# Layer-norm reciprocal root through Ln and Exp on the scalar engine, with the first block's adjacency exponentials moved ahead of layer 2

A Trainium2 kernel in raw Bass, reviewed for correctness before it was run.

## The reference

~~~python
import numpy as np
import jax
import jax.numpy as jnp
def _softmax(x, axis=-1):
    return jax.nn.softmax(x, axis=axis)
def _gelu(x):
    return jax.nn.gelu(x, approximate=True)
def _silu(x):
    return jax.nn.silu(x)
def _sigmoid(x):
    return jax.nn.sigmoid(x)
def _layernorm(x, axis=-1, eps=1e-5):
    m = jnp.mean(x, axis=axis, keepdims=True)
    v = jnp.var(x, axis=axis, keepdims=True)
    return (x - m) / jnp.sqrt(v + eps)
def _scatter_add(tgt, idx, src, axis=0):
    return tgt.at[idx].add(src)
def _segment_sum(src, seg, n):
    return jax.ops.segment_sum(src, seg, n)
kernel_name = 'mk_adj_preln_d2_adj_512_ac8174'
def setup_inputs(seed: int = 0):
    np.random.seed(seed)
    _w = jnp.asarray
    def _rec_inputs():
        import jax
        import jax.numpy as jnp
        _gk = jax.random.key(seed)
        x = -0.0002928 + 1 * jax.random.normal(jax.random.fold_in(_gk, 1), (3327, 512), jnp.float32)
        _a = jax.random.bernoulli(jax.random.fold_in(_gk, 2), 0.00961827, (3327, 3327))
        _a = jnp.logical_or(_a, jnp.eye(3327, dtype=bool))
        _af = _a.astype(jnp.float32)
        adj = _af
        return x, adj
    x, adj = _rec_inputs()
    def _L0_gnn_setup():
        import jax, jax.numpy as jnp
        import numpy as np
        N = 8192
        F_IN = 512
        F_OUT = 512
        DENSITY = 0.01
        key = jax.random.key(seed)
        k_x, k_adj, k_w, k_b = jax.random.split(key, 4)
        input_features = jax.random.normal(k_x, (N, F_IN), dtype=jnp.float32)
        adj = (jax.random.uniform(k_adj, (N, N)) < DENSITY).astype(jnp.float32)
        idx = jnp.arange(N)
        adj = adj.at[idx, idx].set(1.0)
        W = jax.random.normal(k_w, (F_IN, F_OUT), dtype=jnp.float32) / np.sqrt(F_IN)
        b = jax.random.normal(k_b, (F_OUT,), dtype=jnp.float32) * 0.01
        return {'input_features': input_features, 'adj': adj, 'W': W, 'b': b}
    _L0_gnn_all = _L0_gnn_setup()
    _L0_gnn_in = {k: v for k, v in _L0_gnn_all.items() if k in ('W', 'b', )}
    del _L0_gnn_all
    def _L1_gnn_setup():
        import jax, jax.numpy as jnp
        import numpy as np
        N_HEADS = 4
        N_HIDDEN = 512
        SLOPE = 0.01
        NEG = -1000000000.0
        key = jax.random.key(seed)
        k1, k2, k3, k4 = jax.random.split(key, 4)
        N, F_IN = (8192, 512)
        h = jax.random.normal(k1, (N, F_IN), dtype=jnp.float32)
        W = jax.random.normal(k2, (F_IN, N_HIDDEN * N_HEADS), dtype=jnp.float32) * 0.05
        a = jax.random.normal(k3, (N_HEADS, 2 * N_HIDDEN, 1), dtype=jnp.float32) * 0.05
        adj_mat = jnp.where(jax.random.uniform(k4, (N, N)) < 0.01, 0.0, NEG).astype(jnp.float32)
        return {'h': h, 'adj_mat': adj_mat, 'W': W, 'a': a}
    _L1_gnn_all = _L1_gnn_setup()
    _L1_gnn_in = {k: v for k, v in _L1_gnn_all.items() if k in ('W', 'a', )}
    del _L1_gnn_all
    return {
        "x": x,
        "adj": adj,
        "L0_gnn_W": _L0_gnn_in["W"],
        "L0_gnn_b": _L0_gnn_in["b"],
        "L1_gnn_W": _L1_gnn_in["W"],
        "L1_gnn_a": _L1_gnn_in["a"],
    }
def reference(x, adj, L0_gnn_W, L0_gnn_b, L1_gnn_W, L1_gnn_a):
    import jax
    import jax.numpy as jnp
    def _L0_gnn_ref(input_features, adj, W, b):
        import jax, jax.numpy as jnp
        import numpy as np
        N = 8192
        F_IN = 512
        F_OUT = 512
        DENSITY = 0.01
        A = (adj != 0).astype(input_features.dtype)
        hidden = input_features @ W + b
        deg = jnp.sum(A, axis=0)
        return A @ hidden / deg[:, None]
    def _L1_gnn_ref(h, adj_mat, W, a):
        import jax, jax.numpy as jnp
        import numpy as np
        N_HEADS = 4
        N_HIDDEN = 512
        SLOPE = 0.01
        NEG = -1000000000.0
        N = h.shape[0]
        ht = (h @ W).reshape(N, N_HEADS, N_HIDDEN).transpose(1, 0, 2)
        a_src = a[:, :N_HIDDEN, 0]
        a_dst = a[:, N_HIDDEN:, 0]
        src = jnp.einsum('hnd,hd->hn', ht, a_src)
        dst = jnp.einsum('hnd,hd->hn', ht, a_dst)
        e = jax.nn.leaky_relu(src[:, :, None] + dst[:, None, :], SLOPE) + adj_mat[None]
        att = jax.nn.softmax(e, axis=-1)
        h_prime = jnp.einsum('hij,hjd->hid', att, ht)
        return h_prime.mean(axis=0)
    h = jnp.maximum(_layernorm(x, axis=-1), 0.0)
    x = x + _L0_gnn_ref(h, adj, L0_gnn_W, L0_gnn_b)
    h = jnp.maximum(_layernorm(x, axis=-1), 0.0)
    x = x + _L1_gnn_ref(h, adj, L1_gnn_W, L1_gnn_a)
    return x
_drawn_inputs = setup_inputs
def setup_inputs(seed=0):
    import zlib
    import numpy as np
    out = dict(_drawn_inputs(seed))
    spreads = {}
    factors = {'L0_gnn_b': 6.089, 'L1_gnn_a': 5.031}
    for name, (base, spread) in spreads.items():
        noise = np.random.default_rng([zlib.crc32(name.encode()), seed]).standard_normal(out[name].shape)
        drawn = base * np.exp(spread * noise) if base else spread * noise
        out[name] = jnp.asarray(drawn.astype(out[name].dtype))
    for name, factor in factors.items():
        out[name] = (out[name] * factor).astype(out[name].dtype)
    return out
~~~

## The kernel before

This version passed the check below.

Parts that the change does not touch are left out, as marked.

~~~python
import math
from contextlib import ExitStack
import concourse.bass as bass
from concourse import mybir
F32 = mybir.dt.float32
F16 = mybir.dt.float16
ALU = mybir.AluOpType
ACT = mybir.ActivationFunctionType
AX_X = mybir.AxisListType.X
RMAX = bass.bass_isa.ReduceOp.max
N = 3327
P = 128
NT = (N + P - 1) // P
NP = NT * P
LASTP = N - (NT - 1) * P
LAST16 = LASTP - LASTP % 16
D = 512
KT = D // P
H = 4
PAIRS = NT // 2
BW = 512
NB = (NP + BW - 1) // BW
FULL = NP // BW
LASTW = NP - FULL * BW
IT = BW // P
EPS = 1e-5
SLOPE = 0.01
HS = 2.0 ** 11
PS = 2.0 ** 15
ZS = 2.0 ** -27
WS = 2.0 ** 15
SH = 2.0 ** -17
COEF0 = 1.0 / (SH * HS * WS)
RS = 2.0 ** -5
COEF = RS / (ZS * HS * WS * H)
TINY = 1e-30
ADJ_RING = 4
A_RING = 11
A_MORE = 4
A_GROW = 58
ROW_SLOT = 10
T_RING = 3
HL_RING = 3
def width(b):
    return BW if not isinstance(b, int) or b < FULL else LASTW
def gnn_kernel(nc, x, adjT, W0, b0, W1, a1, out):
    x1_dram = nc.dram_tensor("x1_dram", (NP, D), F32, kind="Internal").ap()
    max_dram = nc.dram_tensor("max_dram", (NP,), F32, kind="Internal").ap()
    c_dram = nc.dram_tensor("c_dram", (H, NP), F32, kind="Internal").ap()
# ... lines 50 to 52 left out
    with ExitStack() as ctx:
        def sb(name, size, dt):
            return ctx.enter_context(nc.sbuf_tensor(name, [P, size], dt))
        def sem(name):
            return ctx.enter_context(nc.semaphore(name))
# ... lines 58 to 100 left out
        z16 = z_reg[:].rearrange("p (s k i) -> p s k i", s=2, k=KT)
        t_ring = t_reg[:].rearrange("p (s u d) -> p s u d", s=3, u=2)
        hl_ring = hl_reg[:].rearrange("p (r s u i) -> p r s u i", r=HL_RING, s=2, u=2)
        p_acc = ao_reg[:, 0:4 * BW].rearrange("p (a u i) -> p a u i", a=2, u=2)
        acc16 = p_acc[:, :, 1].bitcast(F16).rearrange("p a (s i) -> p a s i", s=2)
# ... lines 106 to 115 left out
        mv = sb("mv", NT * 2, F32)
        ve = sb("ve", NT, F32)
        sd = sb("sd", NT, F32)
        y0 = sb("y0", NT, F32)
        y1 = sb("y1", NT, F32)
        rs = sb("rs", NT, F32)
# ... lines 122 to 164 left out
        ev4 = ev.rearrange("p (q h t) -> p q h t", q=2, h=H)
        vv4 = vv[:].rearrange("p (q h t) -> p q h t", q=3, h=H)
        cc3 = rows_c[:].rearrange("p (h t) -> p h t", h=H)
        z_ps = ctx.enter_context(nc.psum_tensor("z_ps", [P, KT, 512], F32))
        o_ps = ctx.enter_context(nc.psum_tensor("o_ps", [P, 3, 512], F32))
        c_ps = ctx.enter_context(nc.psum_tensor("c_ps", [P, 512], F32))
        sc_ps = c_ps[:, 0:NT * 4 * H].rearrange("p (t s r) -> p t s r", t=NT, s=2)
        o16 = o_ps[:].bitcast(F16)
        s_var = sem("s_var")
        s_sqrt = sem("s_sqrt")
        s_ln = sem("s_ln")
        dve_step = sem("dve_step")
        steps = [0]
        def link(dve, ins):
            steps[0] += 1
            ins.then_inc(dve_step, 1)
            dve.wait_ge(dve_step, steps[0])
        def ln_variances(dve, t0, t1, written, n_written, count, n_count):
            dve.wait_ge(written, n_written)
            for t in range(t0, t1):
                nc.vector.bn_aggr(mv3[:, t], bst3[:, t]).then_inc(count, 1)
            dve.wait_ge(count, n_count)
            nc.vector.tensor_scalar(ve[:, t0:t1], mv3[:, t0:t1, 1], EPS, None, ALU.add).then_inc(s_var, 1)
        def ln_scalars(dve, t0, t1, group):
            c = slice(t0, t1)
            dve.wait_ge(s_sqrt, group + 1)
            link(dve, nc.vector.reciprocal(y0[:, c], sd[:, c]))
            link(dve, nc.vector.tensor_tensor(y1[:, c], y0[:, c], y0[:, c], ALU.mult))
            link(dve, nc.vector.scalar_tensor_tensor(out=y1[:, c], in0=y1[:, c], scalar=-0.5 * HS, in1=ve[:, c],
                                                     op0=ALU.mult, op1=ALU.mult))
            link(dve, nc.vector.scalar_tensor_tensor(out=rs[:, c], in0=y1[:, c], scalar=1.5 * HS, in1=y0[:, c],
                                                     op0=ALU.add, op1=ALU.mult))
            nc.vector.scalar_tensor_tensor(out=nb[:, c], in0=mv3[:, c, 0], scalar=-1.0, in1=rs[:, c],
                                           op0=ALU.mult, op1=ALU.mult).then_inc(s_ln, 1)
        def ln_sqrt(act, t0, t1, group):
            act.wait_ge(s_var, group + 1)
            nc.scalar.activation(sd[:, t0:t1], ve[:, t0:t1], ACT.Sqrt).then_inc(s_sqrt, 1)
        order = [FULL] + list(range(FULL))
        NA = NB * PAIRS
        LAST0 = NA - PAIRS
        groups0 = [(0, 2), (2, 4), (4, 6), (6, 8), (8, 12), (12, 18), (18, NT)]
        BIAS_PE = 12
        L0 = order[-1] * IT
        groups1 = [(t, t + IT) for t in range(0, L0, IT)] + [(FULL * IT, NT), (L0, L0 + 2),
                                                             (L0 + 2, L0 + 3), (L0 + 3, L0 + 4)]
        groups_mx = [(t, min(t + IT, NT)) for t in range(0, NT, IT)]
        tiles1 = [t for t0, t1 in groups1 for t in range(t0, t1)]
        pairs1 = [t // 2 for t in tiles1[::2]]
        NG0, NG1 = len(groups0), len(groups1)
        EARLY = 4
        def stats_at(t):
            return 2 + t // 2 if t < 20 else t - 8
        def group_at(c):
            return stats_at(groups0[c][1] - 1)
        def tiles_of(c):
            return sum(t1 - t0 for t0, t1 in groups1[:c])
        def o_count(n):
            return sum(width(b) // P for b in order[:n])
# ... lines 223 to 234 left out
        def acc0(n, it):
            if n % 2 == 0:
                return z_ps[:, it]
            return o_ps[:, it] if it < 3 else c_ps[:]
        x_in = [sem(f"x_in{c}") for c in range(NG0)]
        x_first = sem("x_first")
        w0_in = [sem(f"w0_in{k}") for k in range(KT)]
# ... lines 242 to 321 left out
        def load_c(sp, b, h):
            W = width(b)
            sp.dma_start(c_bc[:, h, 0:W], c_dram[h, bass.ds(b * BW, W)].partition_broadcast(P)
                         ).then_inc(c_in[h], 16)
        def load_max(sp, b):
            W = width(b)
            sp.dma_start(max_bc[:, 0:W], max_dram[bass.ds(b * BW, W)].partition_broadcast(P)).then_inc(mb_in, 16)
        def load_e(sp, b, p):
            W = width(b)
# ... lines 331 to 338 left out
        SPLIT_STEP = 4
        LATE_T = 2
        LN1_AT = [5 + 2 * m for m in range(NT - 1 - LATE_T)]
        LATE_SPLIT = PAIRS - IT // 2
        EARLY_N = 4
        early_max = [FULL, 0, 1, 2]
        late_max = [3, 4, 5]
        LATE_MAX_AT = [4, 17, 27]
        MR_AT = 36
        MAX_PE = EARLY_N * PAIRS + 5
        MAX_DVE = MAX_PE + A_RING + A_MORE
        SUM_G = LAST0 + 2
        BACK_G = SUM_G + 8
# ... lines 352 to 357 left out
        t1_ready = sem("t1_ready")
        p_ready = sem("p_ready")
        acc_done = sem("acc_done")
        hi_ready = sem("hi_ready")
        lo_ready = sem("lo_ready")
        hl_free = sem("hl_free")
        z_bank = sem("z_bank")
        z_hi = sem("z_hi")
# ... lines 366 to 368 left out
        acc_lo = sem("acc_lo")
        rs_ps = sem("rs_ps")
        rs_sb = sem("rs_sb")
        rinv_done = sem("rinv_done")
        o_done = sem("o_done")
        o_out = sem("o_out")
        rest_st = sem("rest_st")
        LOOP0, LOOP1 = 5, PAIRS - 2
        E_PRE = LOOP0 + 2
        E_PRE0 = 3
        E_LATE = PAIRS - LOOP1
        assert LOOP1 - LOOP0 + (LOOP1 - LOOP0 + 1) == PAIRS
        def seg_next(b, h):
            return (b, h + 1) if h < H - 1 else ((b + 1, 0) if not isinstance(b, int) or b < FULL else None)
        def o_before(b, h):
            if isinstance(b, int) and b == FULL:
                return FULL * H * IT + h * (LASTW // P)
            return (b * H + h) * IT
        def e_of(b, h, p):
# ... lines 388 to 398 left out
            with eng.Fori(first, FULL - 1) as b:
                body(b)
            body(FULL - 1)
            body(FULL)
        def exp_e(act, b, p):
            W = width(b)
            act.wait_ge(e_sub, b * NT + p * 2 + 2)
            e = e_blk[:, bass.ds(p * 2, 2), 0:W]
            nc.scalar.activation(e, e, ACT.Exp).then_inc(e_ready, 1)
        def subtract_max(dve, b, p):
            W = width(b)
            if isinstance(b, int) and b == 0 and isinstance(p, int):
                dve.wait_ge(e_in[p], 16)
                dve.wait_ge(mb_in, 16)
            else:
                dve.wait_ge(e_here, b * PAIRS + p + 1)
            for u in range(2):
                e = e_blk[:, p * 2 + u, 0:W]
                nc.vector.tensor_tensor(e, e, max_bc[:, 0:W], ALU.subtract).then_inc(e_sub, 1)
        def layer2_sync(sp):
            def store(b):
                sp.wait_ge(o_out, (b + 1) * H * IT + 2 if not isinstance(b, int) or b < FULL
                           else FULL * H * IT + H * LASTW // P + 1)
                if isinstance(b, int) and b == FULL:
                    r0, r1 = FULL * BW, FULL * BW + P
                    sp.dma_start(out[r0:r1, :], out_acc[:, 0]).then_inc(out_st, 16)
# ... lines 425 to 431 left out
            def body(b):
                if not isinstance(b, int) or b < FULL:
                    nxt = b + 1
                    for h in range(H - 1):
                        sp.wait_ge(p_ready, (b * H + h + 1) * NT)
                        load_c(sp, nxt, h)
                    sp.wait_ge(e_sub, (b + 1) * NT)
                    load_max(sp, nxt)
                    for p in range(PAIRS):
                        sp.wait_ge(p_ready, (b * H + H - 1) * NT + 2 * p + 2)
                        load_e(sp, nxt, p)
                    sp.wait_ge(p_ready, (b + 1) * H * NT)
                    load_c(sp, nxt, H - 1)
                store(b)
# ... lines 446 to 452 left out
        def layer2_gpsimd(pool):
# ... lines 454 to 458 left out
            def add_halves(b, h):
                W = width(b)
                pool.wait_ge(acc_done, (b * H + h + 1) * PAIRS + T_RING)
                nc.gpsimd.tensor_tensor(p_acc[:, h % 2, 0, 0:W], p_acc[:, h % 2, 0, 0:W], p_acc[:, h % 2, 1, 0:W],
                                        ALU.add).then_inc(acc_sum, 1)
# ... lines 464 to 474 left out
        def layer2_scalar(act, c_first, c_rows, high1_one):
            def t1(b, h, p):
                W = width(b)
# ... lines 478 to 484 left out
                    elif p == 1:
                        act.wait_ge(c0_sb, 1)
                elif isinstance(p, int) and p == 0:
                    act.wait_ge(c_in[h], (b + (h > 0)) * 16)
                act.wait_ge(acc_done, g + 1)
                for u in range(2):
                    nc.scalar.activation(t_ring[:, g % T_RING, u, 0:W], row, ACT.Relu,
                                         bias=vv4[:, 2, h, bass.ds(p * 2 + u, 1)],
                                         scale=vv4[:, 1, h, bass.ds(p * 2 + u, 1)]).then_inc(t1_ready, 1)
            def step(b, h, p, after=None):
                W = width(b)
                g = (b * H + h) * PAIRS + p
                after = after or ((b, h, p + 1) if not isinstance(p, int) or p < PAIRS - 1 else None)
                if after:
                    t1(*after)
                if e_of(b, h, p):
                    exp_e(act, *e_of(b, h, p))
                act.wait_ge(hl_free, g + 1)
                act.wait_ge(p_ready, g * 2 + 2)
                nc.scalar.activation(hl_ring[:, g % HL_RING, 0, :, 0:W], t_ring[:, g % T_RING, :, 0:W],
                                     ACT.Copy).then_inc(hi_ready, 1)
            def evacuate(b, h):
                W = width(b)
                q = b * H + h
                act.wait_ge(o_done, o_before(b, h) + 1)
                for k in range(KT):
                    if k < KT - 1:
                        act.wait_ge(z_bank, q * (KT - 1) + k + 1)
                    else:
                        act.wait_ge(hl_free, (q + 1) * PAIRS + HL_RING)
                    nc.scalar.activation(z16[:, 0, k, 0:W], z_ps[:, k, 0:W], ACT.Copy,
                                         scale=ZS).then_inc(z_hi, 1)
                act.wait_ge(acc_sum, q + 1)
                nc.scalar.activation(acc16[:, h % 2, 0, 0:W], p_acc[:, h % 2, 0, 0:W], ACT.Copy,
                                     scale=RS).then_inc(acc_hi, 1)
            def segment(b, h):
                nxt = seg_next(b, h)
                for p in range(2, LOOP0):
                    step(b, h, p)
                    if isinstance(b, int) and b == 0 and h == 0:
                        exp_e(act, 0, E_PRE0 + p - 1)
                        if p == 2:
                            high1_one(1)
                with act.Fori(LOOP0, LOOP1) as p:
                    step(b, h, p)
                for p in range(LOOP1, PAIRS - 1):
                    step(b, h, p)
                step(b, h, PAIRS - 1, after=nxt and (*nxt, 0))
                if nxt:
                    for p in range(2):
                        step(*nxt, p)
                evacuate(b, h)
            t1(0, 0, 0)
            exp_e(act, 0, 1)
            for u in range(2):
                act.wait_ge(p_ready, u + 1)
                nc.scalar.activation(hl_ring[:, 0, 0, u], t_ring[:, 0, u],
                                     ACT.Copy).then_inc(f_hi if u == 0 else hi_ready, 1)
            c_first()
            t1(0, 0, 1)
            step(0, 0, 1)
            exp_e(act, 0, 2)
            exp_e(act, 0, 3)
            c_rows()
            def body(b):
                for h in range(H):
                    segment(b, h)
            blocks(act, body, first=1)
            r1 = FULL * BW + P
            for c in range(2):
                cols = slice(c * D // 2, (c + 1) * D // 2)
                act.wait_ge(o_out, FULL * H * IT + H * LASTW // P + 2 + c)
                nc.scalar.dma_start(out[r1 + LAST16:N, cols], out_acc[LAST16:LASTP, 1, cols]).then_inc(rest_st, 16)
            act.wait_ge(rest_st, 32)
        def layer2_vector(dve, split1_one):
            def lo_part(b, h, p):
                W = width(b)
                g = (b * H + h) * PAIRS + p
                dve.wait_ge(hi_ready, g + 1)
                nc.vector.tensor_tensor(hl_ring[:, g % HL_RING, 1, :, 0:W], t_ring[:, g % T_RING, :, 0:W],
                                        hl_ring[:, g % HL_RING, 0, :, 0:W], ALU.subtract).then_inc(lo_ready, 1)
            def accumulate(b, h, p):
                W = width(b)
                q = b * H + h
                g = q * PAIRS + p
                tp = t_ring[:, g % T_RING, :, 0:W]
                acc = p_acc[:, h % 2, :, 0:W]
                if isinstance(p, int) and p == 0:
                    dve.wait_ge(rs_ps, q + 1)
                    nc.vector.tensor_scalar(acc, tp, 1.0, None, ALU.mult).then_inc(acc_done, 1)
                else:
                    dve.wait_ge(acc_done, g + T_RING)
                    nc.vector.tensor_tensor(acc, acc, tp, ALU.add).then_inc(acc_done, 1)
            def step(b, h, p, before=None, lone=False):
                W = width(b)
# ... lines 580 to 584 left out
                for u in range(2):
                    dve.wait_ge(t1_ready, g * 2 + u + 1)
                    tu = t_ring[:, g % T_RING, u, 0:W]
                    nc.vector.scalar_tensor_tensor(out=tu, in0=tu, scalar=vv4[:, 0, h, bass.ds(p * 2 + u, 1)],
                                                   in1=e_blk[:, bass.ds(p * 2 + u, 1), 0:W]
                                                   .rearrange("p o i -> p (o i)"),
                                                   op0=ALU.add, op1=ALU.mult).then_inc(p_ready, 1)
                if before:
                    lo_part(*before)
                if e_of(b, h, p):
                    subtract_max(dve, *e_of(b, h, p))
                if before:
                    accumulate(*before)
            def evacuate_z(b, h):
                W = width(b)
# ... lines 600 to 609 left out
            def row_factors(b, h):
                q = b * H + h
                n = width(b) // P
                dve.wait_ge(rs_ps, q + 3)
                nc.vector.reciprocal(rinv[:, 0:n], c_ps[:, 0:n]).then_inc(rinv_done, 1)
                dve.wait_ge(rinv_done, q + 1)
                nc.vector.tensor_scalar(rcoef[:, 0:n], rinv[:, 0:n], coef0[:], None,
# ... lines 617 to 638 left out
            def segment(b, h):
                for p in range(4, LOOP0):
                    step(b, h, p)
                with dve.Fori(LOOP0, LOOP1) as p:
                    step(b, h, p)
                for p in range(LOOP1, PAIRS):
                    step(b, h, p)
                last = (b, h, PAIRS - 1)
                nxt = seg_next(b, h)
                if nxt:
                    step(*nxt, 0, before=last)
                    step(*nxt, 1)
                else:
                    lo_part(*last)
                    dve.wait_ge(p_ready, (b * H + H) * NT)
                    accumulate(*last)
                evacuate_z(b, h)
                if nxt:
                    step(*nxt, 2)
                row_factors(b, h)
                add_out(b, h, [0])
                if nxt:
                    step(*nxt, 3)
                add_out(b, h, range(1, width(b) // P))
            step(0, 0, 0)
            for u in range(2):
                if u == 0:
                    dve.wait_ge(f_hi, 1)
                else:
                    dve.wait_ge(hi_ready, 1)
                nc.vector.tensor_tensor(hl_ring[:, 0, 1, u], t_ring[:, 0, u], hl_ring[:, 0, 0, u],
                                        ALU.subtract).then_inc(f_lo if u == 0 else lo_ready, 1)
            last = vv[:].rearrange("p (r t) -> p r t", t=NT)[:, :, NT - 1]
            nc.vector.tensor_scalar(last, last, valid[:, NT - 1:NT], None, ALU.mult).then_inc(s_vmask, 1)
            accumulate(0, 0, 0)
            step(0, 0, 1, lone=True)
            subtract_max(dve, 0, E_PRE0 + 2)
            lo_part(0, 0, 1)
            step(0, 0, 2, lone=True)
            accumulate(0, 0, 1)
            subtract_max(dve, 0, E_PRE0 + 3)
            step(0, 0, 3)
            split1_one(1)
            def body(b):
                for h in range(H):
                    segment(b, h)
            blocks(dve, body, first=1)
        def layer2_tensor(pe):
            def pair(b, h, p, first=False, last=False, before=None):
                W = width(b)
                g = (b * H + h) * PAIRS + p
                r = g % HL_RING
                pe.wait_ge(lo_ready, g + 1)
                for k in range(KT):
                    if before is not None:
                        pe.wait_ge(z_lo, before * KT + k + 1)
                    for u in range(2):
                        hk = [h16[:, bass.ds(p * 2 + u, 1), s, k * P:(k + 1) * P].rearrange("p o i -> p (o i)")
                              for s in range(2)]
                        for n, (hs, ps) in enumerate(((0, 0), (0, 1), (1, 0))):
                            mm = nc.tensor.matmul(z_ps[:, k, 0:W], hk[hs], hl_ring[:, r, ps, u, 0:W],
                                                  start=first and u == 0 and n == 0,
                                                  stop=last and u == 1 and n == 2)
                    if k == KT - 1:
                        mm.then_inc(hl_free, 1)
                    elif last:
                        mm.then_inc(z_bank, 1)
# ... lines 706 to 714 left out
            def project(b, h):
                W = width(b)
# ... lines 717 to 757 left out
            for u in range(2):
# ... lines 759 to 762 left out
                for k in range(KT):
                    for n, (hs, ps) in enumerate(((0, 0), (0, 1), (1, 0))):
                        mm = nc.tensor.matmul(z_ps[:, k], h16[:, u, hs, k * P:(k + 1) * P], hl_ring[:, 0, ps, u],
                                              start=u == 0 and n == 0, stop=False)
            mm.then_inc(hl_free, 1)
            pe.wait_ge(late_in, 16)
            def body(b):
# ... lines 770 to 772 left out
        with nc.Block() as block:
            @block.sync
            def _(sp):
                def load_x(c):
                    t0, t1 = groups0[c]
                    sp.dma_start(xs[:, t0:t1], x_t[:, t0:t1, :]).then_inc(x_in[c], 16)
                def load_adj(g):
                    n, p = divmod(g, PAIRS)
                    W = width(order[n])
# ... lines 782 to 907 left out
            def _(dve):
                def awork(g):
                    n, p = divmod(g, PAIRS)
                    b, s = order[n], g % ADJ_RING
                    W = width(b)
# ... lines 913 to 1036 left out
                def reduce_max(c, i, bank):
                    t0, t1 = groups_mx[c]
                    dve.wait_ge(mt_ps, i + 1)
                    nc.vector.tensor_reduce(rows_mx[:, t0:t1],
                                            bank[:, 0:(t1 - t0) * P].rearrange("p (t i) -> p t i", i=P),
                                            AX_X, ALU.max).then_inc(mt_red, 1)
                nc.vector.memset(credits[:, 6:7], 0.0).then_inc(acc_done, T_RING)
                nc.vector.memset(credits[:, 7:8], 0.0).then_inc(hl_free, HL_RING)
                nc.vector.memset(credits[:, 8:9], 0.0).then_inc(rs_ps, 2)
                nc.vector.memset(credits[:, 9:10], 0.0).then_inc(rs_sb, 1)
# ... lines 1047 to 1154 left out
                def variances1(c):
                    t0, t1 = groups1[c]
                    ln_variances(dve, t0, t1, x1_bst, tiles_of(c + 1), s_mv1, tiles_of(c + 1))
                def early1(n):
# ... lines 1159 to 1163 left out
                    if n == 2:
                        variances1(0)
                        ln_scalars(dve, *groups1[0], NG0)
                    if n == 4:
                        split1(0)
# ... lines 1169 to 1175 left out
                    if n == 10:
                        variances1(1)
                        ln_scalars(dve, *groups1[1], NG0 + 1)
                done = 6
                for g in range(done, NA):
# ... lines 1181 to 1195 left out
                split = 2
                for c, (t0, t1) in enumerate(groups1):
                    i0, i1 = tiles_of(c), tiles_of(c + 1)
                    if c < 2:
                        continue
                    if c == NG1 - 1:
                        split1_one(0)
                        for p in range(E_PRE0):
                            subtract_max(dve, 0, p)
                    for i in range(i0, i1, 2):
                        x1_sums(i, min(i + 2, i1))
# ... lines 1207 to 1210 left out
                    while split < min(i0 // 2, PAIRS - 1):
                        split1(split)
                        split += 1
                    ln_scalars(dve, t0, t1, NG0 + c)
                    for i, at in enumerate((2, 3, 5)):
                        if c == at:
# ... lines 1217 to 1225 left out
                dve.wait_ge(s_sdc, 5)
                link(dve, nc.vector.tensor_reduce(dmx[:], sd_rt, AX_X, ALU.max))
                subtract_max(dve, 0, E_PRE0)
                dve.wait_ge(sd_ps, NT)
                nc.vector.tensor_tensor(dmx[:], dmx[:], sc_ps[:, L0 + 3, 0], ALU.max).then_inc(s_dmx, 1)
                link(dve, nc.vector.tensor_scalar(sdc3[:, L0 + 3], sc_ps[:, L0 + 3, 0], 1.0, None, ALU.mult))
                dve.wait_ge(s_dall, 1)
                dh = dall[:].rearrange("p (h r) -> p h r", r=2)[:, :, 1:2].broadcast_to((P, H, NT))
                link(dve, nc.vector.tensor_tensor(qq3, sd4[:, :, 0], dh, ALU.add))
                link(dve, nc.vector.scalar_tensor_tensor(out=lk3, in0=qq3, scalar=SLOPE, in1=qq3,
                                                         op0=ALU.mult, op1=ALU.max))
                nc.vector.scalar_tensor_tensor(out=cc3, in0=qq3, scalar=SLOPE, in1=lk3,
                                               op0=ALU.mult, op1=ALU.subtract).then_inc(s_carg, 1)
                nc.vector.tensor_tensor(dn3, sd4[:, :, 1], dh, ALU.subtract).then_inc(s_dn, 1)
                dve.wait_ge(s_vv, 2)
                nc.vector.tensor_scalar(vv4[:, 2], ev4[:, 0], -PS, None, ALU.mult).then_inc(s_vvp, 1)
                nc.vector.tensor_scalar(vv[:, 0:2 * H * NT], ev, PS, None, ALU.mult).then_inc(s_vvp, 1)
                dve.wait_ge(s_vvp, 2)
                subtract_max(dve, 0, E_PRE0 + 1)
                layer2_vector(dve, split1_one)
            @block.scalar
            def _(act):
                def group0(c):
                    ln_sqrt(act, *groups0[c], c)
                def relu0(t):
                    for c, (t0, t1) in enumerate(groups0):
                        if t == t0:
                            act.wait_ge(s_ln, c + 1)
                    nc.scalar.activation(xs[:, t], xs[:, t], ACT.Relu, bias=nb[:, t:t + 1],
                                         scale=rs[:, t:t + 1]).then_inc(h0_relu, 1)
                def transposed_hi(t):
                    act.wait_ge(tp_ps, t + 1)
                    if t >= 3:
                        act.wait_ge(hid_ps, t - 2)
                    nc.scalar.activation(ht0[:, t % 3, 0], o_ps[:, t % 2].rearrange("p (k i) -> p k i", k=KT),
                                         ACT.Copy).then_inc(ht_hi, 1)
                def hidden_hi(t):
                    if t < BIAS_PE:
                        act.wait_ge(hid_ps, t + 1)
                        nc.scalar.activation(hid16[:, t, 0], hid_bank(t), ACT.Copy,
                                             scale=SH).then_inc(hid_hi, 1)
                    else:
                        act.wait_ge(hid_sum, t - BIAS_PE + 1)
                        nc.scalar.activation(hid16[:, t, 0], hid32[:, t % 3], ACT.Copy).then_inc(hid_hi, 1)
                def degrees(g):
                    n, p = divmod(g, PAIRS)
                    W = width(order[n])
                    Wv = W if order[n] < FULL else W - (NP - N)
                    act.wait_ge(a_ready, g + 1)
                    for u in range(2):
                        if g >= 1:
                            act.wait_ge(a_act, 2 * g + u - 1)
                        nc.scalar.activation(junk[:, u, 0:Wv], a_ring[a_slot[g]][:, u, 0:Wv], ACT.Copy,
                                             accum_out=degp3[:, 2 * p + u, n:n + 1]).then_inc(a_act, 1)
                def evacuate(n):
# ... lines 1281 to 1283 left out
                    for it in range(last + 1):
                        if it < last:
                            act.wait_ge(o_ready, before + it + 1)
                        else:
                            act.wait_ge(a_pe, (n + 1) * PAIRS)
                        nc.scalar.activation(xs[:, b * IT + it], acc0(n, it), ACT.Copy).then_inc(o_sb, 1)
                def w1_high(k):
                    act.wait_ge(wr_in[k], 16)
                    nc.scalar.activation(w16[:, k, :, 0], w_again, ACT.Copy, scale=wsc[:, 0:1]).then_inc(w_hi, 1)
                def w0_high(k):
                    act.wait_ge(s_w0sc, 1)
                    nc.scalar.activation(w0_16[:, 0, k], w0_raw[:, k * D:(k + 1) * D], ACT.Copy,
                                         scale=w0sc[:]).then_inc(s_w0hi, 1)
                group0(0)
                relu0(0)
# ... lines 1299 to 1303 left out
                group0(1)
                nc.scalar.activation(b0_16, b0_bc, ACT.Copy, scale=w0sc[:]).then_inc(s_b0hi, 1)
                relu0(2)
                relu0(3)
# ... lines 1308 to 1317 left out
                for i in range(6, NT + 5):
# ... lines 1319 to 1322 left out
                    if 4 <= i < NT:
                        relu0(i)
                    for c in range(4, NG0):
                        if i == group_at(c):
                            group0(c)
                def relu1(i):
# ... lines 1329 to 1336 left out
                    nc.scalar.activation(ln1_stage[:, j % 2, i % 2], x1, ACT.Relu, bias=nb[:, t:t + 1],
                                         scale=rs[:, t:t + 1]).then_inc(st1_ready, 1)
                def high1(j):
                    t = tiles1[2 * j]
                    act.wait_ge(st1_ready, 2 * j + 2)
                    if t == L0:
                        act.wait_ge(mt_ps, NB)
                    h = late_h[:, 0:2] if t == L0 else h16[:, t:t + 2]
                    nc.scalar.activation(h[:, :, 0], ln1_stage[:, j % 2], ACT.Copy).then_inc(hi1_done, 1)
                for g in range(NA):
                    if g == SUM_G + 2:
                        ln_sqrt(act, *groups1[0], NG0)
                    if g == NA - 1:
                        ln_sqrt(act, *groups1[1], NG0 + 1)
                    degrees(g)
                    for j in range(2):
                        if g == SUM_G + 3 + j:
                            act.wait_ge(s_ln, NG0 + 1)
                            relu1(2 * j)
                            relu1(2 * j + 1)
                            high1(j)
                    for k in range(KT):
                        if g == RELOAD0 + SPLIT_STEP * k + 1:
# ... lines 1360 to 1363 left out
                def transposed1(i):
# ... lines 1365 to 1369 left out
                    if i < NT - 1:
                        nc.scalar.activation(ht1_16[:, i % 2], o16[:, i % 2].rearrange("p (s k i) -> p s k i", s=2, k=KT),
                                             ACT.Copy).then_inc(tr_sb, 1)
                    else:
                        nc.scalar.activation(ht1[:, i % 2], o_ps[:, i % 2].rearrange("p (k i) -> p k i", k=KT),
                                             ACT.Copy).then_inc(tr_sb, 1)
                def max_rows():
                    act.wait_ge(mr_ps, 1)
                    nc.scalar.activation(max_st[0:NT], o_ps[0:NT, 2, 0:P], ACT.Copy).then_inc(mr_sb, 1)
                def high1_one(u):
                    act.wait_ge(st1_ready, NT - 1 + u)
                    if u == 1:
                        act.wait_ge(a_pe, NA)
                    h = late_h[:, 2] if u == 0 else h16[:, tiles1[NT - 1]]
                    nc.scalar.activation(h[:, 0], ln1_stage[:, (PAIRS - 1) % 2, u], ACT.Copy).then_inc(hi1_done, 1)
                def relus1(c):
                    act.wait_ge(s_ln, NG0 + c + 1)
                def next_sqrt(c):
                    ln_sqrt(act, *groups1[c + 1], NG0 + c + 1)
                relus1(1)
                relu1(4)
                relu1(5)
                high1(2)
                transposed1(0)
                relu1(6)
                relu1(7)
                transposed1(1)
                high1(3)
                next_sqrt(1)
                transposed1(2)
                back = 3
                for c in range(2, 5):
                    relus1(c)
                    for j in (2 * c, 2 * c + 1):
                        relu1(2 * j)
                        transposed1(back)
                        relu1(2 * j + 1)
                        high1(j)
                        if j == 2 * c + 1:
                            next_sqrt(c)
                        transposed1(back + 1)
                        back += 2
                for c in (5, 6):
                    i0 = tiles_of(c)
                    relus1(c)
                    relu1(i0)
                    transposed1(back)
                    relu1(i0 + 1)
                    high1(i0 // 2)
                    next_sqrt(c)
                    transposed1(back + 1)
                    back += 2
                    if c == 5:
                        max_rows()
                transposed1(back)
                relus1(7)
                relu1(NT - 2)
                high1_one(0)
                for i in range(back + 1, NT - 2):
                    transposed1(i)
                next_sqrt(7)
                transposed1(NT - 2)
                relus1(8)
                relu1(NT - 1)
                transposed1(NT - 1)
                exp_e(act, 0, 0)
                act.wait_ge(s_carg, 1)
                nc.scalar.activation(cc3, cc3, ACT.Exp, scale=wacoef[:, 0:1]).then_inc(s_cexp, 1)
                act.wait_ge(s_dn, 1)
                for q in range(2):
                    nc.scalar.activation(ev4[:, q], dn3, ACT.Exp, scale=wacoef[:, q:q + 1]).then_inc(s_vv, 1)
                def c_first():
                    act.wait_ge(x1_out[0], 16 * sum((NA + i) % ADJ_RING == 0 for i in range(PAIRS - EARLY)))
                    nc.scalar.activation(c_bc[:, 0], o_ps[:, 1], ACT.Copy).then_inc(c0_sb, 1)
                def c_rows():
                    act.wait_ge(mr_out, 16)
                    act.wait_ge(cr_ps, 1)
                    nc.scalar.activation(c_st[0:H * NT], o_ps[0:H * NT, 0, 0:P], ACT.Copy).then_inc(cr_sb, 1)
                layer2_scalar(act, c_first, c_rows, high1_one)
            @block.tensor
# ... lines 1450 to 1643 left out
def kernel(x, adj, L0_gnn_W, L0_gnn_b, L1_gnn_W, L1_gnn_a):
# ... lines 1645 to 1660 left out
    args = [nc.dram_tensor(name, a.shape, mybir.dt.from_np(a.dtype), kind="ExternalInput").ap()
            for name, a in arrays.items()]
    out = nc.dram_tensor("out_dram", (N, D), F32, kind="ExternalOutput").ap()
# ... lines 1664 to 1667 left out
~~~

## The change

The layer-norm factor 1/sqrt(var+eps) now comes from `Ln` followed by `Exp` with scale -0.5 on the scalar engine, and the existing Newton step refines it. This drops the vector reciprocal and keeps the scalar engine on functions that can share one table set. With no `Sqrt` left late in layer 1, the `exp_e` calls for the first pairs of block 0 move into the tail of the transposes. The matching `subtract_max` calls move earlier, some split into halves, and the start of layer 2 is reordered so that `t1` and `high` for the first pairs wait less.

~~~diff
--- before.py
+++ after.py
@@ -170,9 +170,10 @@
         c_ps = ctx.enter_context(nc.psum_tensor("c_ps", [P, 512], F32))
         sc_ps = c_ps[:, 0:NT * 4 * H].rearrange("p (t s r) -> p t s r", t=NT, s=2)
         o16 = o_ps[:].bitcast(F16)
         s_var = sem("s_var")
-        s_sqrt = sem("s_sqrt")
+        s_log = sem("s_log")
+        s_root = sem("s_root")
         s_ln = sem("s_ln")
         dve_step = sem("dve_step")
         steps = [0]
         def link(dve, ins):
@@ -186,20 +187,21 @@
             dve.wait_ge(count, n_count)
             nc.vector.tensor_scalar(ve[:, t0:t1], mv3[:, t0:t1, 1], EPS, None, ALU.add).then_inc(s_var, 1)
         def ln_scalars(dve, t0, t1, group):
             c = slice(t0, t1)
-            dve.wait_ge(s_sqrt, group + 1)
-            link(dve, nc.vector.reciprocal(y0[:, c], sd[:, c]))
+            dve.wait_ge(s_root, group + 1)
             link(dve, nc.vector.tensor_tensor(y1[:, c], y0[:, c], y0[:, c], ALU.mult))
             link(dve, nc.vector.scalar_tensor_tensor(out=y1[:, c], in0=y1[:, c], scalar=-0.5 * HS, in1=ve[:, c],
                                                      op0=ALU.mult, op1=ALU.mult))
             link(dve, nc.vector.scalar_tensor_tensor(out=rs[:, c], in0=y1[:, c], scalar=1.5 * HS, in1=y0[:, c],
                                                      op0=ALU.add, op1=ALU.mult))
             nc.vector.scalar_tensor_tensor(out=nb[:, c], in0=mv3[:, c, 0], scalar=-1.0, in1=rs[:, c],
                                            op0=ALU.mult, op1=ALU.mult).then_inc(s_ln, 1)
-        def ln_sqrt(act, t0, t1, group):
+        def ln_root(act, t0, t1, group):
             act.wait_ge(s_var, group + 1)
-            nc.scalar.activation(sd[:, t0:t1], ve[:, t0:t1], ACT.Sqrt).then_inc(s_sqrt, 1)
+            nc.scalar.activation(sd[:, t0:t1], ve[:, t0:t1], ACT.Ln).then_inc(s_log, 1)
+            act.wait_ge(s_log, group + 1)
+            nc.scalar.activation(y0[:, t0:t1], sd[:, t0:t1], ACT.Exp, scale=-0.5).then_inc(s_root, 1)
         order = [FULL] + list(range(FULL))
         NA = NB * PAIRS
         LAST0 = NA - PAIRS
         groups0 = [(0, 2), (2, 4), (4, 6), (6, 8), (8, 12), (12, 18), (18, NT)]
@@ -374,9 +376,9 @@
         o_out = sem("o_out")
         rest_st = sem("rest_st")
         LOOP0, LOOP1 = 5, PAIRS - 2
         E_PRE = LOOP0 + 2
-        E_PRE0 = 3
+        E_PRE0 = 4
         E_LATE = PAIRS - LOOP1
         assert LOOP1 - LOOP0 + (LOOP1 - LOOP0 + 1) == PAIRS
         def seg_next(b, h):
             return (b, h + 1) if h < H - 1 else ((b + 1, 0) if not isinstance(b, int) or b < FULL else None)
@@ -404,16 +406,16 @@
             W = width(b)
             act.wait_ge(e_sub, b * NT + p * 2 + 2)
             e = e_blk[:, bass.ds(p * 2, 2), 0:W]
             nc.scalar.activation(e, e, ACT.Exp).then_inc(e_ready, 1)
-        def subtract_max(dve, b, p):
+        def subtract_max(dve, b, p, us=(0, 1)):
             W = width(b)
             if isinstance(b, int) and b == 0 and isinstance(p, int):
                 dve.wait_ge(e_in[p], 16)
                 dve.wait_ge(mb_in, 16)
             else:
                 dve.wait_ge(e_here, b * PAIRS + p + 1)
-            for u in range(2):
+            for u in us:
                 e = e_blk[:, p * 2 + u, 0:W]
                 nc.vector.tensor_tensor(e, e, max_bc[:, 0:W], ALU.subtract).then_inc(e_sub, 1)
         def layer2_sync(sp):
             def store(b):
@@ -490,20 +492,22 @@
                 for u in range(2):
                     nc.scalar.activation(t_ring[:, g % T_RING, u, 0:W], row, ACT.Relu,
                                          bias=vv4[:, 2, h, bass.ds(p * 2 + u, 1)],
                                          scale=vv4[:, 1, h, bass.ds(p * 2 + u, 1)]).then_inc(t1_ready, 1)
-            def step(b, h, p, after=None):
+            def high(b, h, p):
                 W = width(b)
                 g = (b * H + h) * PAIRS + p
+                act.wait_ge(hl_free, g + 1)
+                act.wait_ge(p_ready, g * 2 + 2)
+                nc.scalar.activation(hl_ring[:, g % HL_RING, 0, :, 0:W], t_ring[:, g % T_RING, :, 0:W],
+                                     ACT.Copy).then_inc(hi_ready, 1)
+            def step(b, h, p, after=None):
                 after = after or ((b, h, p + 1) if not isinstance(p, int) or p < PAIRS - 1 else None)
                 if after:
                     t1(*after)
                 if e_of(b, h, p):
                     exp_e(act, *e_of(b, h, p))
-                act.wait_ge(hl_free, g + 1)
-                act.wait_ge(p_ready, g * 2 + 2)
-                nc.scalar.activation(hl_ring[:, g % HL_RING, 0, :, 0:W], t_ring[:, g % T_RING, :, 0:W],
-                                     ACT.Copy).then_inc(hi_ready, 1)
+                high(b, h, p)
             def evacuate(b, h):
                 W = width(b)
                 q = b * H + h
                 act.wait_ge(o_done, o_before(b, h) + 1)
@@ -521,9 +525,9 @@
                 nxt = seg_next(b, h)
                 for p in range(2, LOOP0):
                     step(b, h, p)
                     if isinstance(b, int) and b == 0 and h == 0:
-                        exp_e(act, 0, E_PRE0 + p - 1)
+                        exp_e(act, 0, E_PRE0 + p - 2)
                         if p == 2:
                             high1_one(1)
                 with act.Fori(LOOP0, LOOP1) as p:
                     step(b, h, p)
@@ -534,18 +538,16 @@
                     for p in range(2):
                         step(*nxt, p)
                 evacuate(b, h)
             t1(0, 0, 0)
-            exp_e(act, 0, 1)
             for u in range(2):
                 act.wait_ge(p_ready, u + 1)
                 nc.scalar.activation(hl_ring[:, 0, 0, u], t_ring[:, 0, u],
                                      ACT.Copy).then_inc(f_hi if u == 0 else hi_ready, 1)
             c_first()
             t1(0, 0, 1)
-            step(0, 0, 1)
-            exp_e(act, 0, 2)
-            exp_e(act, 0, 3)
+            high(0, 0, 1)
+            t1(0, 0, 2)
             c_rows()
             def body(b):
                 for h in range(H):
                     segment(b, h)
@@ -671,13 +673,12 @@
             last = vv[:].rearrange("p (r t) -> p r t", t=NT)[:, :, NT - 1]
             nc.vector.tensor_scalar(last, last, valid[:, NT - 1:NT], None, ALU.mult).then_inc(s_vmask, 1)
             accumulate(0, 0, 0)
             step(0, 0, 1, lone=True)
-            subtract_max(dve, 0, E_PRE0 + 2)
             lo_part(0, 0, 1)
             step(0, 0, 2, lone=True)
             accumulate(0, 0, 1)
-            subtract_max(dve, 0, E_PRE0 + 3)
+            subtract_max(dve, 0, E_PRE0 + 2, (1,))
             step(0, 0, 3)
             split1_one(1)
             def body(b):
                 for h in range(H):
@@ -1236,18 +1237,20 @@
                                                          op0=ALU.mult, op1=ALU.max))
                 nc.vector.scalar_tensor_tensor(out=cc3, in0=qq3, scalar=SLOPE, in1=lk3,
                                                op0=ALU.mult, op1=ALU.subtract).then_inc(s_carg, 1)
                 nc.vector.tensor_tensor(dn3, sd4[:, :, 1], dh, ALU.subtract).then_inc(s_dn, 1)
+                subtract_max(dve, 0, E_PRE0 + 1, (0,))
                 dve.wait_ge(s_vv, 2)
                 nc.vector.tensor_scalar(vv4[:, 2], ev4[:, 0], -PS, None, ALU.mult).then_inc(s_vvp, 1)
                 nc.vector.tensor_scalar(vv[:, 0:2 * H * NT], ev, PS, None, ALU.mult).then_inc(s_vvp, 1)
                 dve.wait_ge(s_vvp, 2)
-                subtract_max(dve, 0, E_PRE0 + 1)
+                subtract_max(dve, 0, E_PRE0 + 1, (1,))
+                subtract_max(dve, 0, E_PRE0 + 2, (0,))
                 layer2_vector(dve, split1_one)
             @block.scalar
             def _(act):
                 def group0(c):
-                    ln_sqrt(act, *groups0[c], c)
+                    ln_root(act, *groups0[c], c)
                 def relu0(t):
                     for c, (t0, t1) in enumerate(groups0):
                         if t == t0:
                             act.wait_ge(s_ln, c + 1)
@@ -1344,11 +1347,11 @@
                     h = late_h[:, 0:2] if t == L0 else h16[:, t:t + 2]
                     nc.scalar.activation(h[:, :, 0], ln1_stage[:, j % 2], ACT.Copy).then_inc(hi1_done, 1)
                 for g in range(NA):
                     if g == SUM_G + 2:
-                        ln_sqrt(act, *groups1[0], NG0)
+                        ln_root(act, *groups1[0], NG0)
                     if g == NA - 1:
-                        ln_sqrt(act, *groups1[1], NG0 + 1)
+                        ln_root(act, *groups1[1], NG0 + 1)
                     degrees(g)
                     for j in range(2):
                         if g == SUM_G + 3 + j:
                             act.wait_ge(s_ln, NG0 + 1)
@@ -1383,10 +1386,10 @@
                     h = late_h[:, 2] if u == 0 else h16[:, tiles1[NT - 1]]
                     nc.scalar.activation(h[:, 0], ln1_stage[:, (PAIRS - 1) % 2, u], ACT.Copy).then_inc(hi1_done, 1)
                 def relus1(c):
                     act.wait_ge(s_ln, NG0 + c + 1)
-                def next_sqrt(c):
-                    ln_sqrt(act, *groups1[c + 1], NG0 + c + 1)
+                def next_root(c):
+                    ln_root(act, *groups1[c + 1], NG0 + c + 1)
                 relus1(1)
                 relu1(4)
                 relu1(5)
                 high1(2)
@@ -1394,9 +1397,9 @@
                 relu1(6)
                 relu1(7)
                 transposed1(1)
                 high1(3)
-                next_sqrt(1)
+                next_root(1)
                 transposed1(2)
                 back = 3
                 for c in range(2, 5):
                     relus1(c)
@@ -1405,9 +1408,9 @@
                         transposed1(back)
                         relu1(2 * j + 1)
                         high1(j)
                         if j == 2 * c + 1:
-                            next_sqrt(c)
+                            next_root(c)
                         transposed1(back + 1)
                         back += 2
                 for c in (5, 6):
                     i0 = tiles_of(c)
@@ -1415,9 +1418,9 @@
                     relu1(i0)
                     transposed1(back)
                     relu1(i0 + 1)
                     high1(i0 // 2)
-                    next_sqrt(c)
+                    next_root(c)
                     transposed1(back + 1)
                     back += 2
                     if c == 5:
                         max_rows()
@@ -1426,14 +1429,17 @@
                 relu1(NT - 2)
                 high1_one(0)
                 for i in range(back + 1, NT - 2):
                     transposed1(i)
-                next_sqrt(7)
+                    if i >= NT - 5:
+                        exp_e(act, 0, i - (NT - 5))
+                next_root(7)
                 transposed1(NT - 2)
                 relus1(8)
                 relu1(NT - 1)
                 transposed1(NT - 1)
-                exp_e(act, 0, 0)
+                exp_e(act, 0, 2)
+                exp_e(act, 0, 3)
                 act.wait_ge(s_carg, 1)
                 nc.scalar.activation(cc3, cc3, ACT.Exp, scale=wacoef[:, 0:1]).then_inc(s_cexp, 1)
                 act.wait_ge(s_dn, 1)
                 for q in range(2):
~~~

## The check

The check is the build for the chip, then a run in the instruction-level simulator with its race detector on. The run must end, and the outputs must be finite and agree with the reference within bounds. The ways it can end:

A. it passes
B. a data race: two accesses to the same memory (SBUF, PSUM or DRAM) that nothing orders, a PSUM bank conflict among them
C. a semaphore race: a wait that different increments can meet, or an increment or clear that is not ordered with a wait and can change what the wait sees
D. deadlock or hang: instructions wait on each other for ever, whether the build finds the cycle, the simulator stops, or the run times out
E. NaN or inf turns up in an output or on the way
F. wrong values: finite, but they differ from the reference by more than the check allows
G. a read of memory that was never written or still holds another tile's data, or an access out of bounds
H. the build refuses the kernel: no space, an operand or instruction that the hardware rules do not allow, or a check of the builder such as low-precision accumulation
I. the chip stops the program with an error

## The review, before the run

Constants used below: NT = 26, PAIRS = 13, FULL = 6, NG0 = 7, NG1 = 9, LOOP0 = 5, E_PRE = 7, and E_PRE0 is now 4.

**Layer-norm root.** `ln_root` writes `sd` with Ln and then waits `act.wait_ge(s_log, group + 1)`. It writes `y0` with Exp and increments `s_root`. Each group increments both semaphores once, and groups 0 to 15 are issued in order, so the counts hold.
- `y0` is now written by the scalar engine and read by the vector engine after `dve.wait_ge(s_root, group + 1)`.
- Reuse of `y0` in layer 1 is safe. The layer-0 reads sit in `link` calls, which wait for completion before the later `s_var` increment.
- `sd` is reused behind the same chain.
- `ve` is at least about 1e-5, so Ln is finite and Exp gives at most about 316. The Newton step squares the table error away. The ScalarE page of the Trainium skill lists one table set that holds both exp and ln.

**`subtract_max` and `e_sub`.** The vector order is pairs 0–3, 4, 5 (u0, u1), 6 (u0, u1). That is 14 increments in pair order, as before. `exp_e` waits `p * 2 + 2`, so the halves are counted correctly. Pairs 7 and up still come from `e_of`.

**Progress.** The scalar engine waits for `e_sub` in the transpose tail. The vector engine produces those counts at `c == NG1 - 1`, after `split1_one(0)`, whose input `high1_one(0)` is issued before that tail. `next_root(7)` needs `s_var`, which follows the subtractions. No cycle is visible. `e_in[3]` to `e_in[6]` are now awaited earlier than before. Their loads are not shown, which leaves a small risk of deadlock.

**Start of layer 2.** `high(0, 0, 1)` before `t1(0, 0, 2)` is fine: `acc_done >= 3` is met by the credits and `p_ready >= 4` by vector step 1. In `segment`, `E_PRE0 + p - 2` gives pairs 4, 5, 6, each before its own `t1`.

**Exponentials in the transpose tail (least trusted).** `back` starts at 3. The loop over c = 2..4 makes six passes that add 2 each, giving 15. The loop over c = 5, 6 adds 4, giving 19.
- `for i in range(back + 1, NT - 2)` therefore runs i = 20, 21, 22, 23.
- `if i >= NT - 5` holds for i = 21, 22, 23, so `exp_e(act, 0, i - (NT - 5))` handles pairs 0, 1 **and 2**.
- After `transposed1(NT - 1)` the code calls `exp_e(act, 0, 2)` again, then `exp_e(act, 0, 3)`.

`exp_e` works in place: `nc.scalar.activation(e, e, ACT.Exp)`. Its wait, `e_sub >= 6`, is already met, so nothing stops the second call. Pair 2 of block 0 becomes exp(exp(adj - max)). An edge goes from 1 to 2.718 and a non-edge from 0.368 to 1.445. These 256 source nodes get about 2.7 to 3.9 times their weight in all four heads for rows 0–511. Row sums use the same weights, so the result is normalised and finite but belongs to a different softmax. Everywhere else the kernel carries fp16 high and low parts, so the bound is unlikely to absorb this.

**Does a race report come first?** The second Exp reads what the first wrote on the same engine. Between them, `next_root(7)` waits on `s_log` from a later scalar instruction, which orders them. `e_ready` now runs one ahead, so a vector wait counted in pairs could pass before its own pair is done. The vector step also waits `t1_ready`, and each pair's `t1` is issued after its Exp on the in-order scalar queue. The old code already relied on such order: `t1` overwrites `t_ring` behind `acc_done` alone, although `lo_part` also read that slot. A race report is therefore possible but unlikely. All `e_ready` increments come from one engine, so there is no semaphore race.

PSUM use, shapes and dtypes are unchanged, and one extra semaphore is needed.

Chances: A 4%, B 7%, C 2%, D 6%, E 1%, F 77%, G 1%, H 2%, I 0%.
Forecast: F

## The result

The version produced NaN or inf.

~~~text
NonfiniteError: hl_reg has 1 nonfinite elements, 0.000762939453125%
~~~

## The repair

A later version passed the same check. Against the failing version:

~~~diff
--- before.py
+++ after.py
@@ -1291,18 +1291,19 @@
                             act.wait_ge(a_pe, (n + 1) * PAIRS)
                         nc.scalar.activation(xs[:, b * IT + it], acc0(n, it), ACT.Copy).then_inc(o_sb, 1)
                 def w1_high(k):
                     act.wait_ge(wr_in[k], 16)
                     nc.scalar.activation(w16[:, k, :, 0], w_again, ACT.Copy, scale=wsc[:, 0:1]).then_inc(w_hi, 1)
                 def w0_high(k):
                     act.wait_ge(s_w0sc, 1)
                     nc.scalar.activation(w0_16[:, 0, k], w0_raw[:, k * D:(k + 1) * D], ACT.Copy,
                                          scale=w0sc[:]).then_inc(s_w0hi, 1)
+                nc.scalar.preload_act_table_set("natural_log_exp_and_others")
                 group0(0)
                 relu0(0)
                 relu0(1)
                 transposed_hi(0)
                 transposed_hi(1)
                 for k in range(KT):
                     w0_high(k)
                 group0(1)
                 nc.scalar.activation(b0_16, b0_bc, ACT.Copy, scale=w0sc[:]).then_inc(s_b0hi, 1)
@@ -1424,19 +1425,19 @@
                     back += 2
                     if c == 5:
                         max_rows()
                 transposed1(back)
                 relus1(7)
                 relu1(NT - 2)
                 high1_one(0)
                 for i in range(back + 1, NT - 2):
                     transposed1(i)
-                    if i >= NT - 5:
+                    if NT - 5 <= i <= NT - 4:
                         exp_e(act, 0, i - (NT - 5))
                 next_root(7)
                 transposed1(NT - 2)
                 relus1(8)
                 relu1(NT - 1)
                 transposed1(NT - 1)
                 exp_e(act, 0, 2)
                 exp_e(act, 0, 3)
                 act.wait_ge(s_carg, 1)
~~~

## Which parts matter

Each of these was run through the same check:

- only the part of the repair at lines 1300 to 1300 (from `group0(0)`) of the failing version: produced NaN or inf, as before
- only the part of the repair at lines 1433 to 1433 (from `if i >= NT - 5:`) of the failing version: passed the check

## Why

**The fault.** Pair 2 of block 0 is exponentiated twice, because the new calls in the transpose tail of the scalar engine overlap by one.

`back` starts at 3. The six passes over `c = 2..4` bring it to 15, and `c = 5, 6` bring it to 19. So `for i in range(back + 1, NT - 2):` runs `i` = 20, 21, 22, 23. With NT = 26 the guard `if i >= NT - 5:` admits 21, 22 and 23, and `exp_e(act, 0, i - (NT - 5))` handles pairs 0, 1 and 2. After `transposed1(NT - 1)` the code then calls `exp_e(act, 0, 2)` again.

`exp_e` works in place: `nc.scalar.activation(e, e, ACT.Exp)`. Its wait for pair 2, `e_sub >= 6`, was already met by the first call, so no count holds back the second.

**From there to the message.** The adjacency is 0 or 1, with ones on the diagonal, so each real target's maximum is 1. After `subtract_max` an edge is 0 and a non-edge is -1. One Exp gives 1 and 0.368. Two give 2.718 and 1.445.

The weight is formed by `op0=ALU.add, op1=ALU.mult` as max(row·vv1, vv0)·e. The `vv` factors carry `PS` = 2^15. If `dall` is the maximum of dst, as the shown formulas suggest, the attention factor is at most 1. The weight in `t_ring` is then at most 32768 after one Exp.

After two, an edge can reach 2.718 × 32768, about 89063. A non-edge stays at or below 1.445 × 32768, about 47350. The largest finite fp16 value is 65504, so an edge in pair 2 overflows once its factor exceeds about 0.735.

The overflow comes at the copy into `hl_ring` in `high`, which takes the high part with `ACT.Copy`. The message fits: one element at 0.000762939453125% means 131072 elements, which is 128 × 2 × 512. That is the size of one `hl_ring[:, g % HL_RING, 0, :, 0:W]` write at full width. The declaration of `hl_reg` is left out, so fp16 is inferred from the high/low split and from `F16`, the only narrow float named in the printed lines.

**The repair.** `if NT - 5 <= i <= NT - 4:` admits only 21 and 22, so the loop handles pairs 0 and 1. The two later calls handle 2 and 3, and each pair gets one Exp. This line alone passed the check. It cures the fault: every `e_blk` value that enters a weight is again exp(adj - max), and the extra `e_ready` increment goes too.

The line `nc.scalar.preload_act_table_set("natural_log_exp_and_others")` has nothing to do with it. Alone, it still produced NaN or inf. Nothing shown says what the line gains.

**Not settled.** The message names neither the head nor the source and target of the overflowing element. It also does not say whether the high copy or the following `lo_part` raised it. That subtraction would give a nonfinite value too, since a finite value minus inf is infinite. Whether the outputs would also miss the bound without the overflow was not run. No run shows whether the surplus `e_ready` count did harm by itself.

## On a chip

Yes: the second in-place Exp would run on the chip as well and give pair 2 of block 0 the wrong weights, which rests on the code. What the chip writes for a value above the fp16 range is not shown.

## The review in hindsight

The review found the cause. It counted `i` = 20 to 23, saw pair 2 exponentiated twice, and gave the right new values 2.718 and 1.445. It chose F and gave E 1%.

The step that went wrong is "Row sums use the same weights, so the result is normalised and finite". It assumed that the unnormalised weight could grow 2.7 times without leaving its storage range. Normalisation comes only after the weight has passed through `hl_ring`, and the review itself noted that the kernel carries fp16 high and low parts.

The shown lines `PS = 2.0 ** 15` and `nc.vector.tensor_scalar(vv[:, 0:2 * H * NT], ev, PS, None, ALU.mult)` put the largest correct weight near 32768 (if `dall` is the maximum of dst), which leaves a factor just under 2 below 65504. Multiplying the review's own 2.718 by `PS` gives about 89063 and points to E.

## What to carry to other kernels

When calls on an in-place buffer are moved partly into a loop under a guard, list the loop values that pass the guard and check that each index is handled exactly once between the loop and the straight code after it. A wait of the form "count at least n" does not catch a repeated call, because it is already met. Once a wrong factor is known, carry it through every scaled narrow-format store on the way: a scale that leaves less than a factor of 2 of headroom can turn a factor of 2.7 into an infinity before any later normalisation.
